# A change to a kernel

A Trainium2 kernel in raw Bass. Each change is traced through the code before it is run; then its result is given, and at the end why.

## The inputs

From the reference program:

~~~python
kernel_name = 'mk_gnn_resnorm_d4_gnn_r8_1d0580'
~~~

The reference program's inputs, by name, type and shape:

~~~text
x: float32 [6250, 64]
src: int32 [206250]
dst: int32 [206250]
edge_attr_16: float32 [206250, 16]
edge_attr_32: float32 [206250, 32]
L0_gnn_W1: float32 [160, 64]
L0_gnn_b1: float32 [64]
L0_gnn_W2: float32 [64, 64]
L0_gnn_b2: float32 [64]
L1_gnn_W_l: float32 [64, 64]
L1_gnn_b_l: float32 [64]
L1_gnn_W_r: float32 [64, 64]
L1_gnn_b_r: float32 [64]
L1_gnn_W_e: float32 [16, 64]
L1_gnn_att: float32 [4, 16]
L1_gnn_bias: float32 [64]
L1_gnn_gamma: float32 [64]
L1_gnn_beta: float32 [64]
L2_gnn_W: float32 [64, 64]
L2_gnn_a: float32 [128]
~~~

## The kernel

This version passes the check below. Parts that the changes do not touch are left out, as marked.

~~~python
import numpy as np
import concourse.bass as bass
from concourse import mybir
from contextlib import ExitStack
F32 = mybir.dt.float32
BF16 = mybir.dt.bfloat16
I32 = mybir.dt.int32
ALU = mybir.AluOpType
ACT = mybir.ActivationFunctionType
AX = mybir.AxisListType.X
P = 128
N = 6250
E = 206250
D = 64
HEADS = 4
B = 7
Q = 4
GQ = 8
U = 8
NB = -(-E // (P * B))
NT = NB * B
# ... lines 22 to 29 left out
HI = -(-(N + 1) // P)
# ... lines 31 to 35 left out
LAST_C = -(-NB // P)
# ... lines 37 to 44 left out
KEYS = 2 * HI
# ... lines 46 to 48 left out
BUILD = {"mlp": (36, NB, 9, 0), "gatv2": (0, NB, 5, 1755), "gat": (0, 216, 9, 2910)}
NSP = 2910 + 216 * 9
assert all(BUILD[a][3] + (BUILD[a][1] - BUILD[a][0]) * BUILD[a][2] == BUILD[b][3]
           for a, b in (("mlp", "gatv2"), ("gatv2", "gat"))) and NSP >= NS
# ... lines 53 to 57 left out
class Layer:
    def __init__(self, index, name, gathered, window, attr, heads, gather_table, window_table):
        self.index = index
        self.name, self.gathered, self.window, self.attr, self.heads = name, gathered, window, attr, heads
# ... lines 62 to 64 left out
        self.parts = 3 if window == D else 1
        self.win_dt = BF16 if self.parts == 3 else F32
def in_slot(slot):
    return 16 * sum(min(B, ETILES - n * B) for n in range(slot, NB, GQ))
class Batch:
    def __init__(self, loop, c):
        self.loop, self.c = loop, c
        self.q = c % Q
        self.n = loop * U + c
        self.turn = loop * (U // Q) + c // Q
        self.gq = c % GQ
        self.gturn = loop * (U // GQ) + c // GQ
    def __add__(self, d):
        return Batch(self.loop, self.c + d)
    def exists(self):
        return not isinstance(self.n, int) or 0 <= self.n < NB
    def used(self, back=0):
        return self.n + 1 - back
    def landed(self, dmas=1):
        return (self.turn + 1) * (16 * dmas)
    def tiles(self):
        return min(B, ETILES - self.n * B) if isinstance(self.n, int) else B
# ... lines 87 to 90 left out
def wait(eng, sem, count):
    if not isinstance(count, int) or count > 0:
        eng.wait_ge(sem, count)
def over_batches(first, step, eng, start):
    loops = (NB - start) // U - 1
    for n in range(first, start):
        step(Batch(0, n))
# ... lines 98 to 104 stand in the diff
def load_windows(nc, eng, L, S, win, win_in, b, tiles):
    _, bases = nc.values_load_multi_w_load_instructions(
        S["base_row"][0:1, bass.ds(b.n * B + tiles[0], len(tiles))], engines=[eng.engine], min_val=0, max_val=N,
        skip_runtime_bounds_check_because="they are destinations, which lie in 0..N")
    for j, base in zip(tiles, bases):
        eng.dma_start(win[:, b.q, j, :], L.window_table[bass.ds(base, P), :]).then_inc(win_in[b.q], 16)
def edge_pass(nc, L, S, hist):
# ... lines 112 to 117 stand in the diff
        def sb(name, shape, dt=F32):
            return ctx.enter_context(nc.sbuf_tensor(f"{L.name}_{name}", shape, dt))
        def pb(name, shape):
            return ctx.enter_context(nc.psum_tensor(f"{L.name}_{name}", shape, F32))
        def sem(name):
            return ctx.enter_context(nc.semaphore(f"{L.name}_{name}"))
# ... lines 124 to 130 left out
        sums = [pb(f"sums{n}", [P, 512]) for n in range(2)]
        in_psum = pb("in_psum", [P, 2 * 512])
        consts, att_of = in_psum[:, 0:CONSTS // 2].bitcast(BF16), in_psum[:, 2 * 512 - D:2 * 512]
        rel_of, iota_of, lane_of = (consts[:, o:o + w] for o, w in ((0, NT), (NTP, P), (NTP + P, 1)))
        if L.window:
            hot = sb("hot", [P, Q, B, P], L.win_dt)
            win = sb("win", [P, Q, B, L.parts * L.window], L.win_dt)
            z = [pb(f"z{n}", [P, 512]) for n in range(2)]
            zs = sb("zs", [P, Q, B * L.window])
            act_out = sb("act_out", [P, Q, B * L.window])
        if ax:
            attrT = sb("attrT", [P, Q, len(groups), P])
        if soft:
            logits = sb("logits", [P, Q, B * H]) if H > 1 else act_out
            edges = sb("edges", [B * H, Q, 2, P])
# ... lines 146 to 156 stand in the diff
            count_ps = pb("count_ps", [P, 512])
            step_rows = sb("step_rows", [P, HALF, ROW_W], BF16)
            step_in = sb("step_in", [SB, P])
# ... lines 160 to 165 left out
                "p (b e) -> p b e", e=P)
            mixed = S["masks"][:, :, :, :].rearrange("p r a e -> p (r a e)").bitcast(BF16)[:, 0:HALF * P].rearrange(
# ... lines 168 to 174 stand in the diff
        gathered = [S[f"gathered{q}"] for q in range(GQ)]
        rel_in = [sem(f"rel_in{q}") for q in range(Q)]
# ... lines 177 to 183 left out
        act_done = sem("act_done")
        if L.window:
            win_in = [sem(f"win_in{q}") for q in range(Q)]
            hot_made = sem("hot_made")
            z_made = sem("z_made")
        if ax:
            attr_in = [sem(f"attr_in{q}") for q in range(Q)]
        if soft:
# ... lines 192 to 195 left out
            logits_turned = sem("logits_turned")
            prefix_done = sem("prefix_done")
            max_ready = sem("max_ready")
            max_turned = sem("max_turned")
            diff_ready = sem("diff_ready")
            weights_ready = sem("weights_ready")
# ... lines 202 to 204 left out
        blocks_copied = sem("blocks_copied")
# ... lines 206 to 213 left out
        lg_ready = (logits_ready if H > 1 else act_done) if soft else None
        block = ctx.enter_context(nc.Block())
        start = 40 if hist else GQ
        def builds(b):
            return not isinstance(b.n, int) or build_from <= b.n < build_end
        def first_of(b):
            return b.loop * (U * per_batch) + ((b.c - build_from) * per_batch + first_step)
        def built(b, groups=0, back=0):
            return (b.n + (1 - build_from - back)) * len(build_groups) - (len(build_groups) - groups if groups else 0)
# ... lines 223 to 227 left out
        def _(sp):
            def step(i):
                b = i + 2
                if b.exists():
                    wait(sp, masks_made, b.used(Q))
# ... lines 233 to 235 left out
                    if L.window:
                        wait(sp, z_made, b.used(Q))
                        if ax:
                            sp.dma_start(attrT[0:ax * groups[0][1], b.q, :, :],
# ... lines 240 to 250 stand in the diff
                                 block_out[:, o.c % 2, :]).then_inc(blocks_out[o.c % 2], 16)
                if hist and isinstance(i.n, int) and i.n == 1:
# ... lines 253 to 255 left out
                if hist and isinstance(i.n, int) and i.n == 7:
# ... lines 257 to 260 left out
                if soft and b.exists():
                    wait(sp, max_ready, b.used(Q))
# ... lines 263 to 265 left out
                if isinstance(i.n, int):
                    later_writes(i.n)
            def later_writes(n):
# ... lines 269 to 274 left out
                fills = range(NB - 7, NB - 3) if hist else range(1, 9, 2)
# ... lines 276 to 281 left out
            for n in range(NB - Q, NB):
# ... lines 283 to 289 left out
        def _(pool):
            freed = {"mlp": z_added, "gatv2": None, "gat": None, "mean": sums_made}[L.name]
            freed = freed or msg_ready
            for n in range(NB):
                b = Batch(0, n)
                if hist and n in STEPS_AT:
# ... lines 296 to 300 left out
                    for j in range(m):
                        pool.indirect_dma_start(
                            out=step_rows[:, j, :], out_offset=None, in_=S["tile_rows"],
# ... lines 304 to 309 stand in the diff
                        out=G[:, b.gq, j * L.gathered:(j + 1) * L.gathered], out_offset=None, in_=L.gather_table,
                        in_offset=bass.IndirectOffsetOnAxis(ap=S["src_cols"][:, t:t + 1], axis=0)
                    ).then_inc(gathered[b.gq], 16)
        @block.vector
        def _(dve):
            def one_hots(b):
                wait(dve, rel_in[b.q], b.landed())
                wait(dve, z_made, b.used(Q))
                nc.vector.tensor_tensor(hot[:, b.q, :, :], relv[:, b.q, :, :],
                                        bc(lane_of, 2, [P, B, P]), ALU.is_equal).then_inc(hot_made, 1)
            def same_destination(b):
                wait(dve, rel_in[b.q], b.landed())
                wait(dve, sums_made, b.used(Q))
                nc.vector.tensor_tensor(same[:, b.q, :, :], relv[:, b.q, :, :],
                                        bc(rel_of[:, bass.ds(b.n * B, B)], 2, [P, B, P]),
                                        ALU.is_equal).then_inc(masks_made, 1)
            def add_gathered(b):
                wait(dve, gathered[b.gq], b.rows_landed(L.index))
                wait(dve, z_made, b.used())
                if not soft:
                    wait(dve, act_done, b.used(Q))
                w = L.window
                made = z[b.q % 2][:, 0:B * w]
                total = made if soft else zs[:, b.q, :]
# ... lines 334 to 336 left out
            def leaky(b):
                wait(dve, below_made, b.used())
                nc.vector.scalar_tensor_tensor(out=act_out[:, b.q, :], in0=zs[:, b.q, :], scalar=1.0 - SLOPE,
                                               in1=z[b.q % 2][:, 0:B * L.window], op0=ALU.mult, op1=ALU.add
                                               ).then_inc(act_done, 1)
# ... lines 342 to 347 stand in the diff
                wait(dve, max_turned, b.used(Q))
                nc.vector.tensor_tensor_scan(segmax[:, b.q, ::-1], edges[:, b.q, 1, ::-1], lt_ps[:, ::-1],
                                             0.0, ALU.add, ALU.max).then_inc(max_ready, 1)
            def heads_dot(b):
                wait(dve, act_done, b.used())
# ... lines 353 to 355 left out
                wait(dve, att_done, b.used())
                nc.vector.tensor_reduce(logits[:, b.q, :],
                                        zs[:, b.q, :].rearrange("p (r c) -> p r c", c=D // H), AX, ALU.add
                                        ).then_inc(logits_ready, 1)
# ... lines 360 to 366 stand in the diff
                c = D // H
                nc.vector.tensor_tensor(
                    msg[:, b.q, :, 0:D].rearrange("p b (h c) -> p b h c", c=c),
                    Gv[:, b.gq, :, 0:D].rearrange("p b (h c) -> p b h c", c=c),
                    bc(msg[:, b.q, :, D:D + H], 3, [P, B, H, c]), ALU.mult).then_inc(msg_ready, 1)
            def count(b):
                wait(dve, hist_used, b.used(2))
# ... lines 374 to 376 left out
                                        bc(S["lo_cols"][:, bass.ds(b.n * B, B)], 2, [P, B, P]), ALU.is_equal
                                        ).then_inc(hist_ready, 1)
            def step(i):
                if L.window and (i + 1).exists():
                    one_hots(i + 1)
                if i.exists():
# ... lines 383 to 401 stand in the diff
                    count(i)
                if hist and isinstance(i.n, int):
                    step_work(i.n)
                if i.exists() and builds(i):
                    build_hots(i)
            def build_hots(b):
                if hist and isinstance(b.n, int) and b.n == build_from:
                    dve.wait_ge(cols_copied, 2 * (len(LO_TURNS) + len(KEY_TURNS)))
                wait(dve, blocks_made, built(b, back=2))
                cols = bass.ds(first_of(b), per_batch)
                nc.vector.tensor_tensor(hot_src[:, b.c % 2, :, :], bc(iota_of, 1, [P, per_batch, P]),
                                        bc(S["src_lo"][:, cols], 2, [P, per_batch, P]), ALU.is_equal)
                nc.vector.tensor_tensor(hot_key[:, b.c % 2, :, :], bc(iota_of[:, 0:KEYS], 1, [P, per_batch, KEYS]),
                                        bc(S["keys"][:, cols], 2, [P, per_batch, KEYS]), ALU.is_equal
                                        ).then_inc(hots_made, 1)
            chain = Chain(dve, chain_s) if hist else None
            def step_work(n):
# ... lines 419 to 427 left out
                if n == 5:
                    dve.wait_ge(step_turned, 1)
                    v.memset(step_carry[:, 0:1], 0.0)
                    chain(v.tensor_copy(step_carry[:, 1:SB + 1], build_ps[:, D:D + SB]))
                    chain(v.tensor_tensor_scan(step_carry[:, 1:SB + 1], step_carry[:, 1:SB + 1],
                                               step_carry[:, 1:SB + 1], 0.0, ALU.max, ALU.max))
                    chain(v.tensor_tensor(S["step_t"][:, :], build_ps[:, 0:SB], step_carry[:, 0:SB], ALU.max))
                    v.tensor_copy(step_idx[:, :], S["step_t"][:, :]).then_inc(step_found, 1)
                for h, (k, m) in enumerate(HALVES):
                    off, rho_h, mixed_h = step_off[:, k:k + m], rho[:, 0:m, :], mixed[:, 0:m, :]
                    if n == KEYS_AT[h]:
# ... lines 439 to 441 left out
                        chain(v.tensor_tensor(off, S["step_t"][:, k:k + m], S["step_no"][:, k:k + m], ALU.subtract))
# ... lines 443 to 449 left out
                    if n == KEYS_AT[h] + 2:
                        if h:
                            dve.wait_ge(turned_s, len(LO_TURNS) + len(KEY_TURNS))
                        chain(v.scalar_tensor_tensor(out=mixed_h, in0=rho_h, scalar=1.0, in1=rho_h,
                                                     op0=ALU.subtract, op1=ALU.mult))
# ... lines 455 to 461 left out
            if soft:
# ... lines 463 to 465 left out
            if hist:
                dve.wait_ge(hist_used, NB)
                nc.vector.tensor_copy(S["counts"][:, :], count_ps[0:HI, 0:P])
        @block.scalar
        def _(act):
            def copy_sums(b):
                wait(act, sums_made, b.used())
                wait(act, stored[b.q], b.landed_before())
                act.activation(outv[:, b.q, :, 0:L.msg],
                               sums[b.q % 2][:, 0:B * L.msg].rearrange("p (b w) -> p b w", b=B), ACT.Copy
                               ).then_inc(sums_copied, 1)
            def nonlinear(b):
                wait(act, z_added, b.used())
                if soft:
                    wait(act, logits_ready if H > 1 else act_done, b.used(Q))
                    act.activation(zs[:, b.q, :], z[b.q % 2][:, 0:B * L.window], ACT.Relu, scale=-1.0
                                   ).then_inc(below_made, 1)
                else:
                    wait(act, sums_made, b.used(Q))
                    act.activation(act_out[:, b.q, :], zs[:, b.q, :], ACT.Relu).then_inc(act_done, 1)
            def exponentiate(b):
                wait(act, diff_ready, b.used())
# ... lines 488 to 494 stand in the diff
            def copy_block(b, g):
                k, m = build_groups[g]
# ... lines 497 to 503 stand in the diff
                    for to, turns in ((S["src_lo"], LO_TURNS), (S["keys"], KEY_TURNS)):
                        if n - TURN_AT[h] in turns:
# ... lines 506 to 508 left out
                            act.activation(to[:, (k + g) * P:(k + g + w) * P], build_ps[:, 0:w * D].bitcast(BF16),
                                           ACT.Copy).then_inc(cols_copied, 1)
# ... lines 511 to 521 stand in the diff
                    copy_cols(i.n)
                w = i + 2
# ... lines 524 to 531 stand in the diff
            ident = S["ident"]
            def make_z(b):
                wait(pe, hot_made, b.used())
                wait(pe, win_in[b.q], b.landed(B))
                wait(pe, act_done if soft else z_added, b.used(2))
                w = L.window
                if ax:
                    wait(pe, attr_in[b.q], b.landed())
                for t0, nt in groups or [(0, B)]:
                    if ax:
                        g = groups.index((t0, nt))
                        pe.matmul(z[b.q % 2][:, t0 * w:(t0 + nt) * w], attrT[0:nt * ax, b.q, g, :],
                                  S["attr_w"][ax][0:nt * ax, 0:nt * w], start=True, stop=True)
                    for j in range(t0, t0 + nt):
                        for part in range(L.parts):
                            last = pe.matmul(z[b.q % 2][:, j * w:(j + 1) * w], hot[:, b.q, j, :],
                                             win[:, b.q, j, part * w:(part + 1) * w],
                                             start=not ax and part == 0, stop=True, skip_group_check=True)
# ... lines 550 to 564 stand in the diff
                    wait(pe, msg_ready, b.used())
                elif L.window:
                    wait(pe, act_done, b.used())
                else:
                    wait(pe, gathered[b.gq], b.rows_landed(L.index))
                wait(pe, sums_copied, b.used(2))
                for j in range(B):
                    if soft:
                        rhs = msg[:, b.q, j, :]
                    elif L.window:
                        rhs = act_out[:, b.q, j * D:(j + 1) * D]
                    else:
                        rhs = Gv[:, b.gq, j, :]
                    last = pe.matmul(sums[b.q % 2][:, j * L.msg:(j + 1) * L.msg], same[:, b.q, j, :], rhs,
                                     start=True, stop=True)
                last.then_inc(sums_made, 1)
            def add_counts(b):
                wait(pe, hist_ready, b.used())
                for j in range(B):
                    first = isinstance(b.n, int) and b.n == 0 and j == 0
                    final = isinstance(b.n, int) and b.n == NB - 1 and j == B - 1
                    last = pe.matmul(count_ps[0:HI, 0:P], hot_hi[:, b.c % 2, j, :], hot_lo[:, b.c % 2, j, :],
                                     start=first, stop=final, skip_group_check=True)
                last.then_inc(hist_used, 1)
            def build_block(b, g):
# ... lines 590 to 598 stand in the diff
                if n == 4:
                    pe.wait_ge(step_scanned, 1)
                    pe.transpose(build_ps[:, 0:SB], step_run[:, :], ident[0:SB, 0:SB])
                    pe.matmul(build_ps[:, D:D + SB], step_last[:, :], ident[0:SB, 0:SB], start=True, stop=True
                              ).then_inc(step_turned, 1)
                for h, (k, m) in enumerate(HALVES):
                    for source, turns in ((step_rows, LO_TURNS), (mixed, KEY_TURNS)):
                        if n - TURN_AT[h] in turns:
# ... lines 607 to 612 left out
                            turned = build_ps[:, :].bitcast(BF16)
                            for j in range(min(8, m - g)):
                                last = pe.transpose(turned[:, j * P:(j + 1) * P], source[:, g + j, 0:P],
                                                    S["ident_bf"][:, :])
                            last.then_inc(turned_s, 1)
            def step(i):
                p = i + (-1)
                if p.exists() and builds(p):
                    build_block(p, 0)
                if soft and p.exists():
                    turn_max(p)
                if L.window and (i + 1).exists():
# ... lines 625 to 632 stand in the diff
                    turn_steps(i.n)
                if p.exists() and builds(p) and len(build_groups) > 1:
                    build_block(p, 1)
# ... lines 636 to 647 left out
def prepare(nc, L, S, A):
    ctx = ExitStack()
    with ctx:
        def sb(name, shape, dt=F32):
            return ctx.enter_context(nc.sbuf_tensor("prep_" + name, shape, dt))
        def sem(name):
            return ctx.enter_context(nc.semaphore("prep_" + name))
# ... lines 655 to 777 left out
        def _(pool):
# ... lines 779 to 785 left out
            chain(pool.memset(S["ident"][:, :], 0.0))
            chain(pool.affine_select(out=S["ident"][:, :], in_=S["ident"][:, :], compare_op=ALU.not_equal, fill=1.0,
# ... lines 788 to 807 left out
        def _(dve):
# ... lines 809 to 812 left out
            v.tensor_tensor(f["rel"][:, :, :], f["dst"][:, :, :], f["dst"][:, :, 0:1].to_broadcast([P, RB, P]),
                            ALU.subtract).then_inc(rel_ready, 1)
            chain(v.tensor_scalar(hi_int[:, :, :], f["dst"][:, :, :], 1.0 / P, 127.0 / 256.0, ALU.mult,
                                  ALU.subtract))
# ... lines 817 to 822 left out
            v.tensor_copy(S["ident_bf"][:, :], S["ident"][:, :])
# ... lines 824 to 834 left out
            chain(v.tensor_scalar(tile_at[:, :], f["dst"][:, :, 0], 0.5, 0.25, ALU.mult, ALU.subtract))
# ... lines 836 to 841 left out
            chain(v.tensor_scalar(hi_int[:, :, :], f["src"][:, :, :], 1.0 / P, 127.0 / 256.0, ALU.mult, ALU.subtract))
# ... lines 843 to 852 left out
            v.tensor_scalar(both, both, 1.0, BIG, ALU.subtract, ALU.mult)
# ... lines 854 to 863 left out
            v.tensor_tensor(S["through"][:, :], last_a[:, :], last_b[:, :], ALU.is_equal)
        @block.scalar
        def _(act):
# ... lines 867 to 875 left out
            act.activation(f["src"][:, :, :], rows["src"][:, :, :], ACT.Copy).then_inc(src_made, 1)
            act.wait_ge(rel_ready, 1)
            act.activation(rel_bf[:, :, :], f["rel"][:, :, :], ACT.Copy).then_inc(rel_made, 1)
            tables(range(FIRST_CHUNKS))
            for n, (k, r) in enumerate(jobs[SRC_JOBS:]):
                m = min(SG, RB - r)
                act.wait_ge(turned_made, SRC_JOBS + n + 1)
                act.activation(cols[k][:, r * P:(r + m) * P], turned[n % 2][:, 0:m * P], ACT.Copy
# ... lines 884 to 889 left out
        def _(pe):
# ... lines 891 to 899 left out
            for n, (k, r) in enumerate(jobs):
# ... lines 901 to 903 left out
                for j in range(m):
                    last = pe.transpose(turned[n % 2][:, j * P:(j + 1) * P], f[k][:, r + j, :], S["ident"][:, :])
# ... lines 906 to 908 left out
            pe.transpose(scores_ps[0:D, 0:D], S["w3"][:, 0:D], S["ident"][0:D, 0:D]).then_inc(w3_turned, 1)
# ... lines 910 to 912 left out
class Rank:
    def __init__(self, nc, ctx, S):
        def sb(name, shape, dt=F32):
            return ctx.enter_context(nc.sbuf_tensor("rank_" + name, shape, dt))
        def sem(name):
            return ctx.enter_context(nc.semaphore("rank_" + name))
        self.nc, self.S = nc, S
        self.ones, self.upto, self.before = sb("ones", [HI, P]), sb("upto", [HI, P]), sb("before", [HI, 1])
        self.last, self.first, self.whole = sb("last", [P, HI]), sb("first", [P, HI]), sb("whole", [P, HI], I32)
# ... lines 922 to 924 left out
    def on_vector(self, dve, chain, ranked):
        v, S = self.nc.vector, self.S
# ... lines 927 to 934 left out
        chain(v.tensor_scalar(self.last[:, :], self.ps[:, 2 * P:2 * P + HI], 1.0, None, ALU.subtract))
        chain(v.tensor_tensor(self.first[:, :], self.last[:, :], S["degree"][:, :], ALU.subtract))
        chain(v.tensor_scalar(self.first[:, :], self.first[:, :], 1.0, None, ALU.add))
        for e, t in ((self.first, self.tile_f), (self.last, self.tile_l)):
            chain(v.tensor_scalar(self.whole[:, :], e[:, :], 1.0 / P, 127.0 / 256.0, ALU.mult, ALU.subtract))
            chain(v.tensor_copy(t[:, :], self.whole[:, :]))
        v.tensor_tensor(S["spans"][:, :], self.tile_l[:, :], self.tile_f[:, :], ALU.is_gt)
        chain(v.tensor_scalar(self.whole[:, :], self.tile_l[:, :], 1.0 / B, 3.0 / B, ALU.mult, ALU.subtract))
# ... lines 943 to 949 left out
    def on_tensor(self, pe):
        ps, S, upto = self.ps, self.S, self.upto
# ... lines 952 to 954 left out
        pe.transpose(ps[:, P:P + HI], S["counts"][:, :], S["ident"][0:HI, 0:HI])
        pe.transpose(ps[:, 2 * P:2 * P + HI], upto[:, :], S["ident"][0:HI, 0:HI]).then_inc(self.turned, 1)
class Projection:
    def __init__(self, nc, ctx, name, S, jobs):
        self.nc, self.S, self.jobs = nc, S, jobs
# ... lines 960 to 966 left out
    def on_tensor(self, pe, numbers):
        for n in numbers:
            _, k, m, source, _, _ = self.jobs[n]
            wait(pe, self.turned_copied, n - 1)
            for j in range(m):
                last = pe.transpose(self.turned[n % 2][:, j * P:(j + 1) * P], source[:, k + j, :],
                                    self.S["ident"][:, :])
# ... lines 974 to 982 left out
    def on_scalar(self, act, numbers):
        for n in numbers:
# ... lines 985 to 987 left out
            act.activation(self.lhsT[:, n % 2, 0:m * P], self.turned[n % 2][:, 0:m * P], ACT.Copy
# ... lines 989 to 1005 left out
class Tables:
    def __init__(self, nc, ctx, L, S, projection):
        self.nc, self.L, self.S, self.projection = nc, L, S, projection
# ... lines 1009 to 1013 left out
        if L.parts == 3:
            self.parts = ctx.enter_context(nc.sbuf_tensor(n + "_parts", [P, 2, CHUNK, 3 * L.window], BF16))
            self.rounded = ctx.enter_context(nc.semaphore(n + "_rounded"))
            self.left = ctx.enter_context(nc.semaphore(n + "_left"))
    def on_vector(self, dve, c):
        v, L, q = self.nc.vector, self.L, c % 2
# ... lines 1020 to 1029 left out
        if L.parts == 3:
            g, w = L.gathered, L.window
            left = self.table[:, q, 0:m0, g:g + w]
            for part in range(2):
                out = left if part == 0 else self.parts[:, q, 0:m0, 2 * w:3 * w]
                dve.wait_ge(self.rounded, 2 * c + part + 1)
                v.tensor_tensor(out, left, self.parts[:, q, 0:m0, part * w:(part + 1) * w], ALU.subtract
                                ).then_inc(self.left, 1)
    def on_scalar(self, act, c):
        L, q = self.L, c % 2
        if L.parts != 3:
            return
        m0, g, w = CHUNKS[c][1], L.gathered, L.window
        act.wait_ge(self.filled, c + 1)
        wait(act, self.stored[q], 16 * self.stores * (c // 2))
        for part in range(2):
            if part:
                act.wait_ge(self.left, 2 * c + 1)
            act.activation(self.parts[:, q, 0:m0, part * w:(part + 1) * w], self.table[:, q, 0:m0, g:g + w],
                           ACT.Copy).then_inc(self.rounded, 1)
    def store(self, eng, c):
        L, q = self.L, c % 2
        k0, m0 = CHUNKS[c]
        g, w = L.gathered, L.window
# ... lines 1054 to 1060 left out
        else:
            with self.nc.allow_non_contiguous_dma(reason="a column of the window table"):
# ... lines 1063 to 1071 left out
def dense(nc, L, S, nxt):
    soft = L.heads > 0
    H, M, K = L.heads, L.msg, KN
    T, C = S["T_" + L.name], S["C_" + L.name]
    ctx = ExitStack()
    with ctx:
        def sb(name, shape, dt=F32):
            return ctx.enter_context(nc.sbuf_tensor(f"{L.name}_d_{name}", shape, dt))
        def sem(name):
            return ctx.enter_context(nc.semaphore(f"{L.name}_d_{name}"))
# ... lines 1082 to 1090 left out
        if soft:
# ... lines 1092 to 1123 left out
        if L.name == "gat":
            neg = sb("neg", [P, K, D])
            elu_in, clipped, elu_out = sem("elu_in"), sem("clipped"), sem("elu_out")
        if nxt.window:
# ... lines 1128 to 1143 left out
        counts = [min(P, NB - c * P) for c in range(LAST_C)]
        Tv = T.rearrange("(n p b) w -> n p (b w)", p=P, b=B)
        turns = []
        for c in range(LAST_C):
            for j0 in range(0, B, SG):
                turns.append((tail_sums, tails, c, j0, min(SG, B - j0)))
                if soft:
                    turns.append((tail_max, wide, c, j0, min(SG, B - j0)))
        backs = [(s, r, min(SG, RB - r)) for r in range(0, RB, SG) for s in (("state", "top") if soft else ("state",))]
# ... lines 1153 to 1158 left out
        def _(sp):
            if not nxt.window:
# ... lines 1161 to 1183 left out
        def _(pool):
# ... lines 1185 to 1192 left out
            early = EARLY_SOFT if soft else EARLY
# ... lines 1194 to 1204 left out
        def _(pe):
# ... lines 1206 to 1208 left out
            if soft:
                pe.wait_ge(wide_made, 1)
            for n, (dst, src, c, j0, m) in enumerate(turns):
                wait(pe, copied, n - 1)
                k = counts[c]
                for j in range(m):
                    last = pe.transpose(ps[n % 2][0:M, j * P:j * P + k], src[0:k, c, j0 + j, 0:M],
                                        S["ident"][0:k, 0:k])
# ... lines 1217 to 1219 left out
            for n, (s, r, m) in enumerate(backs):
                wait(pe, back_copied, n - 1)
                src = state if s == "state" else top
                for j in range(m):
                    last = pe.transpose(ps[n % 2][:, j * P:j * P + M], src[:, (r + j) * P:(r + j + 1) * P],
                                        S["ident"][0:M, 0:M])
# ... lines 1226 to 1247 left out
        def _(act):
            for n, (dst, src, c, j0, m) in enumerate(turns):
# ... lines 1250 to 1252 left out
                act.activation(
                    dst[:, t0:t0 + k * B].rearrange("f (n b) -> f b n", b=B)[:, j0:j0 + m, :],
                    ps[n % 2][0:M, 0:m * P].rearrange("f (b n) -> f b n", b=m)[:, :, 0:k], ACT.Copy
                ).then_inc(copied, 1)
            if soft:
# ... lines 1258 to 1260 left out
            for n, (s, r, m) in enumerate(backs):
# ... lines 1262 to 1264 left out
                act.activation(rows[:, r:r + m, to],
                               ps[n % 2][:, 0:m * P].rearrange("p (r f) -> p r f", r=m)[:, :, part], ACT.Copy
# ... lines 1267 to 1282 left out
            for c in range(NCH + 2):
                if c < NCH and L.name == "gat":
# ... lines 1285 to 1305 left out
        def _(dve):
# ... lines 1307 to 1310 left out
            def scan_soft():
# ... lines 1312 to 1324 left out
                chain(v.tensor_scalar(gate[:, :], S["through"][0:M, :], 1.0, BIG, ALU.subtract, ALU.mult))
# ... lines 1326 to 1328 left out
                chain(v.tensor_tensor(tail_max[:, :], tail_max[:, :], fade[:, :], ALU.subtract))
                chain(v.tensor_tensor(gate[:, 1:NT], fade[:, 0:NT - 1], fade[:, 1:NT], ALU.subtract))
# ... lines 1331 to 1333 left out
                v.tensor_tensor(gate[:, 1:NT], fade[:, 1:NT], S["through"][0:M, 1:NT], ALU.mult)
# ... lines 1335 to 1340 left out
            def softmax_sums(g):
# ... lines 1342 to 1351 left out
                v.tensor_tensor(weight[:, 0, s, :], last_tile[:, :, M:L.row], up, ALU.subtract)
                v.tensor_tensor(weight[:, 1, s, :], carried_top[:, s, :], up, ALU.subtract).then_inc(shifted, 1)
# ... lines 1354 to 1367 left out
            def batch_norm():
# ... lines 1369 to 1377 left out
                for c in range(NCH):
                    s = span(c)
                    v.tensor_tensor(nodes[:, s, :], nodes[:, s, :], bc(mean[:, :], 1, [P, s.stop - s.start, D]),
                                    ALU.subtract).then_inc(bn_centred, 1)
# ... lines 1382 to 1393 left out
            def combine(c):
# ... lines 1395 to 1399 left out
                if not soft:
# ... lines 1401 to 1403 left out
                elif L.name == "gat":
# ... lines 1405 to 1435 left out
            if soft:
                v.tensor_scalar(unspanned[:, :], S["spans"][:, 0:K], 1.0, BIG, ALU.subtract, ALU.mult)
# ... lines 1438 to 1442 left out
                v.tensor_tensor_scan(state[:, 1:NT], S["through"][0:M, 0:NT - 1], tail_sums[:, 0:NT - 1], 0.0,
                                     ALU.mult, ALU.add).then_inc(scanned, 1)
# ... lines 1445 to 1469 left out
OLD_Q = 4
# ... lines 1471 to 1481 left out
def mean_layer(nc, L, S, out):
    H = len(MEAN_HALVES)
    ctx = ExitStack()
    with ctx:
        def sb(name, shape, dt=F32):
            return ctx.enter_context(nc.sbuf_tensor(f"{L.name}_{name}", shape, dt))
        def sem(name):
            return ctx.enter_context(nc.semaphore(f"{L.name}_{name}"))
        X, left = S["X"], S["work"]
        parts = sb("parts", [P, KN, 3 * W], BF16)
        block = sb("block", [P, SLOTS, SPAN * KEYS], BF16)
# ... lines 1493 to 1505 left out
        old = sb("old", [P, OLD_Q, D])
# ... lines 1507 to 1513 left out
        turned_ps = ctx.enter_context(nc.psum_tensor(f"{L.name}_turned_ps", [P, 512], F32))
# ... lines 1515 to 1532 left out
        def _(sp):
            for j, (s, n) in enumerate(SPANS):
                wait(sp, multiplied, 2 * (j - SLOTS + 1))
                for k in range(0, n, MSTEPS):
                    sp.dma_start(block[:, j % SLOTS, k * KEYS:(k + MSTEPS) * KEYS],
                                 S["blocks"][:, (s + k) * KEYS:(s + k + MSTEPS) * KEYS]
                                 ).then_inc(block_in[2 * (j % SLOTS) + k // MSTEPS], 16)
        @engine_block.gpsimd
        def _(pool):
# ... lines 1542 to 1545 left out
            def fetch_old(c):
                wait(pool, centred, c - OLD_Q + 1)
                w = rows_of(c)
                pool.indirect_dma_start(
                    out=old[0:w, c % OLD_Q, :], out_offset=None, in_=L.gather_table,
# ... lines 1551 to 1566 left out
        def _(pe):
# ... lines 1568 to 1580 left out
            pe.matmul(turned_ps[0:MROWS, 0:H], twice[:, :, :].rearrange("c s r -> c (s r)"),
                      S["ident"][0:H, 0:H], start=True, stop=True).then_inc(turned, 1)
            pe.wait_ge(ones_set, 1)
            for c, (s, n) in enumerate(MEAN_HALVES):
# ... lines 1585 to 1588 left out
                counts = block[:, j % SLOTS, k * KEYS:(k + n) * KEYS].rearrange("p (e h) -> p h e", h=HI)
# ... lines 1590 to 1601 left out
        def _(act):
            for i, (k, m) in enumerate(PARTS_OF):
                act.activation(parts[:, k:k + m, 0:D], X[:, k:k + m, :], ACT.Copy).then_inc(rounded, 1)
                act.wait_ge(lessened, 2 * i + 1)
                act.activation(parts[:, k:k + m, W:W + D], left[:, k:k + m, :], ACT.Copy).then_inc(rounded, 1)
# ... lines 1607 to 1616 left out
            for c in range(H + 2):
                if c < H:
# ... lines 1619 to 1621 left out
                    act.activation(totals[0:w, c % OLD_Q, :], z[c % 2][0:w, 0:W], ACT.Copy).then_inc(copied, 1)
# ... lines 1623 to 1627 left out
        def _(dve):
            v = nc.vector
            chain = Chain(dve, chain_v)
            def split(i):
                k, m = PARTS_OF[i]
                for part in range(2):
# ... lines 1634 to 1636 left out
                    v.tensor_tensor(target, source, parts[:, k:k + m, part * W:part * W + D], ALU.subtract
# ... lines 1638 to 1642 left out
            chain(v.tensor_scalar(lane_half[:, :], lane[:, :], 0.5, 0.25, ALU.mult, ALU.subtract))
# ... lines 1644 to 1653 left out
            chain(v.tensor_scalar(off[0:MROWS, :], turned_ps[0:MROWS, 0:H], low_lane[0:MROWS, 0:1], None,
                                  ALU.subtract))
# ... lines 1656 to 1664 left out
            def join(c):
# ... lines 1666 to 1668 left out
                last = v.scalar_tensor_tensor(
                    out=same[0:w, c % 2, 0:w].rearrange("p (s r) -> p s r", r=2), in0=bc(row[0:w, :], 2, [w, n, 2]),
                    scalar=off[0:w, c:c + 1], in1=slot[0:w, 0:n, :], op0=ALU.subtract, op1=ALU.is_equal)
                if c > 0:
                    u = rows_of(c - 1)
                    last = v.scalar_tensor_tensor(
                        out=carry[0:u, c % 2, 0:w].rearrange("p (s r) -> p s r", r=2),
                        in0=bc(row[0:u, :], 2, [u, n, 2]), scalar=off_next[0:u, c - 1:c], in1=slot[0:u, 0:n, :],
                        op0=ALU.subtract, op1=ALU.is_equal)
# ... lines 1678 to 1684 left out
            def centre(c):
# ... lines 1686 to 1690 left out
                chain(v.scalar_tensor_tensor(out=fresh[0:w, q, :], in0=totals[0:w, q, 0:D],
                                             scalar=per_edge[0:w, q:q + 1], in1=old[0:w, q, :], op0=ALU.mult,
# ... lines 1693 to 1728 left out
def build(nc, A, out):
    def dram(name, shape, dt=F32):
        return nc.dram_tensor(name, shape, dt, kind="Internal").ap()
    layers = [
        Layer(0, "mlp", D, D, 32, 0, dram("mlp_src", [NP, D]), dram("mlp_dst", [NP, 3 * D], BF16)),
        Layer(1, "gatv2", D, D, 16, HEADS, dram("gatv2_src", [NP, D]), dram("gatv2_dst", [NP, 3 * D], BF16)),
        Layer(2, "gat", D + 1, 1, 0, 1, dram("gat_src", [NP, D + 1]), dram("gat_dst", [NP, 1])),
# ... lines 1736 to 1738 left out
    with ctx:
        def sb(name, shape, dt=F32):
            return ctx.enter_context(nc.sbuf_tensor(name, shape, dt))
        row = D + 2 * HEADS
        S = {
# ... lines 1744 to 1748 left out
            "ident": sb("ident", [P, P]), "ident_bf": sb("ident_bf", [P, P], BF16),
            "tri": sb("tri", [HI, HI]), "ones": sb("ones", [P, P]), "counts": sb("counts", [HI, P]),
            "through": sb("through", [D + HEADS, NT]), "carry_row": sb("carry_row", [P, RB], I32),
# ... lines 1752 to 1768 left out
        for L in layers:
# ... lines 1770 to 1774 left out
        for L, weights, cols, bias in zip(layers, ("w1", "wlr", "w3"), (2 * D, 2 * D, D + 2), ("bias0", "bias1", None)):
# ... lines 1776 to 1778 left out
        for n, L in enumerate(layers[:3]):
# ... lines 1780 to 1813 left out
~~~

## The check

Each version is built for the chip and then run in the instruction-level simulator with its race detector on. The run must end, and the outputs must be finite and agree with the reference within bounds. A version can fail by a data race, a semaphore race, a deadlock, NaN or inf, wrong values, a read of memory that it has not written, or a refusal by the build. The simulator fills memory that was never written with NaN and refuses most reads of bytes that still belong to an earlier tile.

## Change 1, to the kernel above

~~~diff
--- before.py
+++ after.py
@@ -98,7 +98,7 @@
     with eng.Fori(0, loops) as it:
         for c in range(U):
             step(Batch(it, start + c))
-    for n in range(start + loops * U, NB + 2):
+    for n in range(start + loops * U, NB + 3):
         step(Batch(0, n))
 def bc(ap, axis, shape):
     return ap.unsqueeze(axis).to_broadcast(shape)
@@ -112,6 +112,7 @@
     soft = L.heads > 0
     H = L.heads
     ax = L.attr
+    sums_after = 2 if soft else 1
     groups = {0: [], 32: [(0, 4), (4, 3)], 16: [(0, 7)]}[ax]
     ctx = ExitStack()
     with ctx:
@@ -146,11 +147,11 @@
             segmax = sb("segmax", [B * H, Q, P])
             diff = sb("diff", [P, Q, B * H])
             msg = sb("msg", [P, Q, B, L.msg])
-            turned_ps = pb("turned_ps", [P, 512])
-            lt_ps = turned_ps[0:B * H, 0:P]
-            mb_all = turned_ps[:, P:P + 2 * P]
-            mb_ps = mb_all[:, 0:B * H]
             mb_cols = B * H + B * H % 2
+            max_at = B * L.window + B * L.window % 2
+            turned_at = [zb[:, 512 - P:512] for zb in z] if max_at + mb_cols <= 512 - P else [pb("turned_ps", [P, P])] * 2
+            lt_in = [bank[0:B * H, :] for bank in turned_at]
+            max_in = [zb[:, max_at:max_at + mb_cols] for zb in z]
         if hist:
             hot_hi = sb("hot_hi", [P, 2, B, HI], BF16)
             hot_lo = sb("hot_lo", [P, 2, B, P], BF16)
@@ -168,7 +169,8 @@
                 "p (b e) -> p b e", e=P)
         build_from, build_end, per_batch, first_step = BUILD[L.name]
         build_groups = [(k, min(GROUP, per_batch - k)) for k in range(0, per_batch, GROUP)]
-        build_ps = pb("build_ps", [P, 512])
+        build_in = [pb(f"build_ps{g}", [P, 512]) for g in range(2 if L.name == "gat" else 1)]
+        build_ps = build_in[0]
         hot_src = sb("hot_src", [P, 2, per_batch, P], BF16)
         hot_key = sb("hot_key", [P, 2, per_batch, KEYS], BF16)
         block_out = sb("block_out", [P, 2, per_batch * KEYS], BF16)
@@ -240,11 +242,12 @@
                                          S["attr"][ax][bass.ds(b.n, 1), :, :, :].rearrange("n g r e -> r (n g) e")
                                          ).then_inc(attr_in[b.q], 16)
                         load_windows(nc, sp, L, S, win, win_in, b, range(0, SP_TILES))
-                o = i + (-2)
+                o = i + (-1 - sums_after)
                 if o.exists():
                     wait(sp, sums_copied, o.used())
                     sp.dma_start(Tv[bass.ds(o.n, 1), :, :].rearrange("a p w -> p (a w)"),
                                  out_rows[:, o.q, :]).then_inc(stored[o.q], 16)
+                o = i + (-2)
                 if o.exists() and builds(o):
                     wait(sp, blocks_copied, built(o))
                     sp.dma_start(S["blocks"][:, bass.ds(first_of(o) * KEYS, per_batch * KEYS)],
@@ -304,6 +307,8 @@
                             in_offset=bass.IndirectOffsetOnAxis(ap=step_idx[:, k + j:k + j + 1], axis=0)
                         ).then_inc(S["steps_in"], 16)
                 wait(pool, freed, b.used(GQ))
+                if L.window:
+                    wait(pool, z_made, b.used(1))
                 for j in range(b.tiles()):
                     t = n * B + j
                     pool.indirect_dma_start(
@@ -342,6 +347,7 @@
             def prefix(b):
                 wait(dve, logits_turned, b.used())
                 wait(dve, edges_in[b.q], b.landed())
+                lt_ps = lt_in[b.q % 2]
                 nc.vector.tensor_tensor_scan(lt_ps, edges[:, b.q, 0, :], lt_ps, 0.0, ALU.add, ALU.max
                                              ).then_inc(prefix_done, 1)
                 wait(dve, prefix_done, b.used())
@@ -360,7 +366,8 @@
             def subtract_max(b):
                 wait(dve, max_turned, b.used())
                 wait(dve, weights_ready, b.used(Q))
-                nc.vector.tensor_tensor(diff[:, b.q, :], logits[:, b.q, :], mb_ps, ALU.subtract
+                nc.vector.tensor_tensor(diff[:, b.q, :], logits[:, b.q, :],
+                                        max_in[b.q % 2][:, 0:B * H], ALU.subtract
                                         ).then_inc(diff_ready, 1)
             def weigh(b):
                 wait(dve, weights_ready, b.used())
@@ -383,19 +390,19 @@
                     if L.window:
                         add_gathered(i)
                 if soft:
-                    p = i + (-1)
+                    p, d = i + (-1), i + (-2)
+                    if d.exists():
+                        subtract_max(d)
                     if p.exists():
                         prefix(p)
                     if i.exists():
                         leaky(i)
                     if i.exists() and H > 1:
                         heads_dot(i)
-                    if p.exists():
-                        subtract_max(p)
                     if i.exists():
                         same_destination(i)
-                    if p.exists():
-                        weigh(p)
+                    if d.exists():
+                        weigh(d)
                 elif i.exists():
                     same_destination(i)
                 if hist and i.exists():
@@ -488,7 +495,7 @@
                 wait(act, sums_made, b.used(Q))
                 wait(act, stored[b.q], b.landed_before())
                 act.activation(outv[:, b.q, :, L.msg:L.row],
-                               mb_ps.rearrange("p (b h) -> p b h", h=H), ACT.Copy)
+                               max_in[b.q % 2][:, 0:B * H].rearrange("p (b h) -> p b h", h=H), ACT.Copy)
                 act.activation(msg[:, b.q, :, D:D + H],
                                diff[:, b.q, :].rearrange("p (b h) -> p b h", h=H), ACT.Exp
                                ).then_inc(weights_ready, 1)
@@ -497,7 +504,8 @@
                 wait(act, blocks_made, built(b, g + 1))
                 if g == 0:
                     wait(act, blocks_out[b.c % 2], (b.loop * (U // 2) + (b.c - build_from) // 2) * 16)
-                act.activation(block_out[:, b.c % 2, k * KEYS:(k + m) * KEYS], build_ps[:, 0:m * KEYS], ACT.Copy
+                act.activation(block_out[:, b.c % 2, k * KEYS:(k + m) * KEYS],
+                               build_in[g % len(build_in)][:, 0:m * KEYS], ACT.Copy
                                ).then_inc(blocks_copied, 1)
             def copy_cols(n):
                 for h, (k, m) in enumerate(HALVES):
@@ -511,11 +519,14 @@
             def step(i):
                 if L.window and i.exists():
                     nonlinear(i)
-                old = i + (-2)
+                if soft and (i + (-2)).exists():
+                    exponentiate(i + (-2))
+                old = i + (-1 - sums_after)
                 if old.exists():
                     copy_sums(old)
-                    if builds(old) and len(build_groups) > 1:
-                        copy_block(old, 1)
+                old = i + (-2)
+                if old.exists() and builds(old) and len(build_groups) > 1:
+                    copy_block(old, 1)
                 if (i + (-1)).exists() and builds(i + (-1)):
                     copy_block(i + (-1), 0)
                 if hist and isinstance(i.n, int):
@@ -524,8 +535,6 @@
                 if L.window and w.exists():
                     wait(act, z_made, w.used(Q))
                     load_windows(nc, act, L, S, win, win_in, w, range(SP_TILES, B))
-                if soft and (i + (-1)).exists():
-                    exponentiate(i + (-1))
             over_batches(-2, step, act, start)
         @block.tensor
         def _(pe):
@@ -550,15 +559,15 @@
                 last.then_inc(z_made, 1)
             def turn_max(b):
                 wait(pe, max_ready, b.used())
-                wait(pe, diff_ready, b.used(1))
-                wait(pe, weights_ready, b.used(1))
-                pe.matmul(mb_all[:, 0:mb_cols], segmax[:, b.q, :], ident[0:B * H, 0:mb_cols], start=True, stop=True
+                wait(pe, diff_ready, b.used(2))
+                wait(pe, weights_ready, b.used(2))
+                pe.matmul(max_in[b.q % 2], segmax[:, b.q, :], ident[0:B * H, 0:mb_cols], start=True, stop=True
                           ).then_inc(max_turned, 1)
             def turn_logits(b):
                 wait(pe, lg_ready, b.used())
-                wait(pe, diff_ready, b.used(1))
-                wait(pe, weights_ready, b.used(1))
-                pe.transpose(lt_ps, logits[:, b.q, :], ident[:, :]).then_inc(logits_turned, 1)
+                wait(pe, max_ready, b.used(1))
+                wait(pe, weights_ready, b.used(2))
+                pe.transpose(lt_in[b.q % 2], logits[:, b.q, :], ident[:, :]).then_inc(logits_turned, 1)
             def make_sums(b):
                 wait(pe, masks_made, b.used())
                 if soft:
@@ -590,9 +599,9 @@
                 k, m = build_groups[g]
                 wait(pe, hots_made, built(b) // len(build_groups) if isinstance(b.n, int)
                      else b.n + (1 - build_from))
-                wait(pe, blocks_copied, built(b, g + 1) - 1)
+                wait(pe, blocks_copied, built(b, g + 1) - len(build_in))
                 for j in range(m):
-                    last = pe.matmul(build_ps[:, j * KEYS:(j + 1) * KEYS], hot_src[:, b.c % 2, k + j, :],
+                    last = pe.matmul(build_in[g % len(build_in)][:, j * KEYS:(j + 1) * KEYS], hot_src[:, b.c % 2, k + j, :],
                                      hot_key[:, b.c % 2, k + j, :], start=True, stop=True)
                 last.then_inc(blocks_made, 1)
             def turn_steps(n):
@@ -625,8 +634,8 @@
                     make_z(i + 1)
                 if soft and i.exists():
                     turn_logits(i)
-                if p.exists():
-                    make_sums(p)
+                if (i + (-sums_after)).exists():
+                    make_sums(i + (-sums_after))
                 if hist and p.exists():
                     add_counts(p)
                 if hist and isinstance(i.n, int) and i.n < start:
~~~

### Trace

1. Hunks in order.
- `over_batches`: the tail runs to `NB + 3`.
- `sums_after = 2 if soft else 1`.
- PSUM: `turned_ps [P,512]` goes. `max_in` lies in the `z` banks at `max_at`. `lt_in` lies in `z` columns 384:512, or in a `[P,P]` tensor.
- `build_in`: two banks for gat, one otherwise.
- SP: the store lags by `-1 - sums_after`; block output keeps -2.
- Pool: adds `wait(pool, z_made, b.used(1))`.
- DVE: `prefix` uses `lt_in`; `subtract_max` and `weigh` move to i-2.
- ACT: `exponentiate` moves to i-2, after `nonlinear`; `copy_sums` moves to i-3 for soft layers; `copy_block` reads `build_in`.
- PE: new waits in `turn_max` and `turn_logits`; `blocks_copied` slack is `len(build_in)`; `make_sums` moves to i-2 for soft.

2. Shapes and banks. HI = 49, KEYS = 98, NB = 231.
- gatv2: B*window = 448, `max_at` = 448, `mb_cols` = 28. Since 476 > 384, the separate tensor is taken. Maxima occupy 448:476 of a 512-column bank.
- gat: B*window = 7, `max_at` = 8, `mb_cols` = 8. Since 16 <= 384, the z bank is used: z 0:7, maxima 8:16, logits 384:512. These are disjoint.
- Printed banks: sums 2, in_psum 2, z 2. mlp adds count 1 and build 1; gatv2 adds turned 1 and build 1; gat adds build 2. Each makes 8 of 8.
- `turned_ps` is now 512 bytes. Whether the following `build_ps0` starts on a bank boundary depends on allocator rules that are not printed, so no finding rests on it.

3. Tail trips. For soft layers the last `subtract_max(230)` falls at i = 232, `make_sums(230)` at PE i = 232, `copy_sums(230)` at ACT i = 233, and the SP store at i = 233. `range(..., NB+3)` ends at 233, so all are reached. Front: in the gat loop i starts at 8, so i-3 = 5 is a real batch. At i = -2, i-3 = -5 fails `exists()`. Block builds keep the -2 and -1 lags, so `build_end` = 216 still matches a tail starting at 216. An integer-only helper such as `later_writes` now also sees n = 233; its body is left out.

4. Does `make_z(b)` write a bank while DVE reads the older maxima there? Take b = 10, bank 0. `make_z(10)` is at PE step 9, after `turn_max(8)`. `subtract_max(8)` is at DVE step 10, after `add_gathered(10)`, which has `wait(dve, z_made, b.used())`, that is z_made >= 11. The read therefore starts after `make_z(10)` ends. `exponentiate(8)` waits for `diff_ready` 9, so it is later too. Closed.

5. The next PE writes into that bank. `turn_logits(10)` in gat waits for `lg_ready` 11 (leaky(10), after `subtract_max(8)` on the DVE queue), `max_ready` 10 and `weights_ready` 9. Thus `exponentiate(8)` is finished. In gatv2 it writes the single turned bank, where `max_ready` 10 covers both scans of prefix(9). `turn_max(10)` waits for `max_ready` 11, `diff_ready` 9 and `weights_ready` 9: leaky(10) came before prefix(10), and the old maxima have been read. `make_z(12)` follows `turn_max(10)` on PE, so prefix(10) has left the bank. Closed for every PE pair.

6. DVE writes against ACT reads. `add_gathered(10)` writes z in bank 0; `nonlinear(10)` waits for `z_added`, and `exponentiate(8)` waits through `subtract_max(8)`, later on DVE. In gat, `prefix(10)` writes bank 0 after `logits_turned` 11, which follows weights_ready 9 and leaky(10). Leaky waited for `below_made`. Closed.

7. DVE reads against ACT reads of one bank. After `add_gathered(10)`, DVE may run `subtract_max(8)` on bank 0 while ACT runs `nonlinear(10)` on bank 0. Nothing printed orders them. Similarly leaky(10) waits only for `below_made` and may overlap `exponentiate(8)`. The byte ranges differ and no side writes, so values are consistent by the data rule. The Trainium skill's PSUM page counts ScalarE-read with VectorE-read of one bank and quadrant as a collision on the chip. Whether the check's detector flags pairs of reads is not printed. This remains an open risk, since the overlap is likely whenever `max_turned` came early.

8. Written bits: `make_z(10)` with `start=True` clears the bits of a bank holding maxima of batch 8 that are still to be read. The PSUM page of the Trainium skill says only bits are cleared and the bytes stay readable. Maxima are complete single matmuls that nothing accumulates onto, so they survive. Conversely, `turn_max(8)` precedes all of `make_z(10)`, and `turn_logits(10)` comes after it, so neither splits an attribute accumulation in gatv2. Closed.

9. Operands. `max_in` is [128,8] or [128,28], written by `segmax` [B*H,P] times `ident[0:B*H,0:mb_cols]`. `subtract_max` takes one PSUM input, and the scan takes `edges` from SBUF with `lt_ps` from PSUM. Transposing logits [128,7] gives [7,128], matching `lt_in`. Readers take only 0:B*H, which turn_max writes in full.

10. Deadlock at step i = 20 (gat). PE `turn_max(19)` needs DVE prefix(19), behind `add_gathered(20)`, which needs `make_z(20)` from PE step 19. `turn_logits(20)` needs leaky(20), whose `below_made` comes from `nonlinear(20)`, and `exponentiate(18)`, whose `diff_ready` precedes leaky on DVE. `make_sums(18)` needs weigh(18), after that exponentiate. `copy_sums(17)` needs `make_sums(17)`, PE step 19. SP at step 20 stores batch 17. Every edge goes backward. Closed.

11. Q = 4 slots. `same_destination(20)` waits for `make_sums(16)`, PE step 18. `exponentiate(18)` reuses batch 14's `outv` and `msg` slots, with waits on `sums_made` 15 and `stored`; that store is at SP step 17. Logits slot 18%4 is overwritten by batch 22 at DVE step 22, after `subtract_max(18)` at step 20. Gather slots are eight deep, with `freed` on `msg_ready`. Closed.

12. `build_in` in gat, batch n: g=0 waits 2n+1-2 = 2n-1, which is the copy of (n-1, 0); g=1 waits 2n, the copy of (n-1, 1). ACT copies (i-2, 1) before (i-1, 0), so the counts name those copies. mlp still waits 2n for g=0, and gatv2 waits n. Closed.

13. The Pool wait asks z_made >= n before gather n. Through `z_added` or `act_done`, `make_z(n-1)` needs at most gather n-3; in the soft layers `turn_max(n-3)`, ahead of it on PE, needs gather n-2, which Pool also issues before gather n. No cycle appears there. The mlp step constants are left out, so their spacing cannot be worked.

14. Weighing. No overlapping byte is left unordered, the lags reach the last batch, and the semaphores agree. The riskiest new access is `subtract_max` reading maxima inside a z bank; against PE it is closed by `wait(dve, z_made, b.used())` in `add_gathered`. The residual risks are the concurrent DVE/ACT reads of one bank, and placement after the 512-byte tensor. The forecast is a pass, with a bank conflict as the leading alternative.

Verdict before the run: it passes the check (chance of passing: 68 in 100).

### Result

The version failed with a data race.

~~~text
PsumBankConflict: PSUM bank conflict (core 0): Activation READ(gatv2_z0) and the earlier DVE READ(gatv2_z0) both use PSUM bank 4, partitions 0-31, and nothing orders them: the earlier instruction is DVE instruction #1769 and engine Activation is only synchronized with DVE instructions through #1768.
Prior Instruction I-23189 : DVE TensorTensor wait:S[gatv2_max_turned]>=1 out=[dt.float32@gatv2_diff_set:[[112, 128], [1, 28]]] in=[dt.float32@gatv2_logits_set:[[112, 128], [1, 28]], dt.float32@gatv2_z0_set+448:[[512, 128], [1, 28]]] op=AluOpType.subtract  update:S[gatv2_diff_ready]++1
Current Instruction I-24303 : ACT Activation wait:S[gatv2_z_added]>=3 out=[dt.float32@gatv2_zs_set+896:[[1792, 128], [1, 448]]] in=[dt.float32@gatv2_z0_set:[[512, 128], [1, 448]], 0, -1, 0] func=ActivationFunctionType.Relu  update:S[gatv2_below_made]++1
~~~

## Trying a fix

Step 7 found both pairs. DVE #1769 is `subtract_max(0)` on gatv2_z0 columns 448:476; the Activation is `nonlinear(2)`, whose z_added>=3 covers DVE only through #1768. The repair tried here orders `subtract_max(b-2)` before `nonlinear(b)`, and `exponentiate(b-2)` before `leaky(b)`.

~~~diff
--- before.py
+++ after.py
@@ -342,4 +342,5 @@
             def leaky(b):
                 wait(dve, below_made, b.used())
+                wait(dve, weights_ready, b.used(2))
                 nc.vector.scalar_tensor_tensor(out=act_out[:, b.q, :], in0=zs[:, b.q, :], scalar=1.0 - SLOPE,
                                                in1=z[b.q % 2][:, 0:B * L.window], op0=ALU.mult, op1=ALU.add
@@ -486,4 +487,5 @@
                 if soft:
                     wait(act, logits_ready if H > 1 else act_done, b.used(Q))
+                    wait(act, diff_ready, b.used(2))
                     act.activation(zs[:, b.q, :], z[b.q % 2][:, 0:B * L.window], ACT.Relu, scale=-1.0
                                    ).then_inc(below_made, 1)
~~~

The count b-1 names batch b-2 on both semaphores, so the bank's four reads run subtract, Relu, the two maxima reads, then leaky. No cycle appears: `subtract_max(b-2)` precedes `leaky(b)` on DVE, and `exponentiate(b-2)` needs nothing from `leaky(b)`. Batches 0 and 1 skip the waits. The risk left is a fault later in gatv2 or gat, in left-out lines or in the tail, that this stop hid. Chance of passing: 82 in 100.

The patched version passed the check.

The run confirms that with the two waits the version passes; neither wait was tested alone, and the patched version was not run on a chip. The patch cures the fault. "the two maxima reads" is false: `exponentiate` reads `max_in` once, since its `Exp` reads `diff` in SBUF. It gives up the overlaps of `nonlinear(b)` with `subtract_max(b-2)` and `leaky(b)` with `exponentiate(b-2)`. Moving `subtract_max` before `add_gathered` would need a new wait against `make_z`.

## Why change 1 failed

The rule, from the message and the Trainium skill's PSUM page, is that two engines may not use one bank and quadrant unordered, even for two reads at different bytes. Before the change the maxima lay in `turned_ps`, which neither `nonlinear` nor `leaky` reads.

A chip would be harmed when the reads overlap: the skill's page measured ScalarE-read with VectorE-read raising `PSUM_COLLISION`, readers mostly getting wrong data.

The trace in hindsight. Step 7 found the exact pair, as batches 8 and 10, and step 14 kept it only as a residual risk. "The byte ranges differ and no side writes, so values are consistent by the data rule" is false for PSUM: the page that step 7 itself cites says colliding readers mostly get wrong data. "Whether the check's detector flags pairs of reads is not printed" is true of the printed check; but the page includes reads against reads, so the unordered pair was a fault by the chip's rule whatever the detector did.

Step 14's "No overlapping byte is left unordered" used bytes where the unit is bank and quadrant, and it forecast a pass over an unordered pair already found.

Step 7's second pair, `leaky(10)` against `exponentiate(8)`, is also real by the code, though no message names it; the patched version orders it. Steps 4 and 5, on PE against the older readers, hold on recount, as do the bank total and the column ranges. Step 12's "mlp still waits 2n for g=0" leaves out `build_from`, which is 36 for mlp: the count is 2(n-36). The count still names the copy just before, so the slip did not bear on the result.

To carry over. When a change packs a second PSUM operand into a bank that another engine reads or writes, list every pair of engines on that bank and quadrant, reads against reads included, and require an order for each pair. A semaphore raised by one DVE instruction does not cover the DVE instruction issued after it.
